# A change to a kernel

A Trainium2 kernel in raw Bass. Each change is traced through the code before it is run; then its result is given, and at the end why.

## The inputs

From the reference program:

~~~python
kernel_name = 'mk_xattn_ffn_d4_seqx_r8_039bb1'
~~~

The reference program's inputs, by name, type and shape:

~~~text
x: float32 [32, 128, 128]
ctx_768: float32 [32, 77, 96]
mask_BxS2_bk0: bool [32, 77]
L0_xattn_q_w: float32 [128, 128]
L0_xattn_q_b: float32 [128]
L0_xattn_kv_w: float32 [96, 256]
L0_xattn_kv_b: float32 [256]
L0_xattn_proj_w: float32 [128, 128]
L0_xattn_proj_b: float32 [128]
L0_ffn_gamma: float32 [128]
L0_ffn_beta: float32 [128]
L0_ffn_Wg: float32 [8, 128]
L0_ffn_bg: float32 [8]
L0_ffn_W1: float32 [8, 512, 128]
L0_ffn_b1: float32 [8, 512]
L0_ffn_W2: float32 [8, 128, 512]
L0_ffn_b2: float32 [8, 128]
L1_xattn_Wq: float32 [128, 1024]
L1_xattn_Wk: float32 [96, 1024]
L1_xattn_Wv: float32 [96, 1024]
L1_xattn_Wo: float32 [1024, 128]
L1_xattn_bo: float32 [128]
L1_ffn_Wg: float32 [128, 24]
L1_ffn_W1: float32 [24, 128, 512]
L1_ffn_b1: float32 [24, 512]
L1_ffn_W2: float32 [24, 512, 128]
L1_ffn_b2: float32 [24, 128]
L1_ffn_ln_hid_w: float32 [4, 512]
L1_ffn_ln_hid_b: float32 [4, 512]
L1_ffn_ln_out_w: float32 [128]
L1_ffn_ln_out_b: float32 [128]
L2_xattn_ln_x_g: float32 [96]
L2_xattn_ln_x_b: float32 [96]
L2_xattn_ln_l_g: float32 [128]
L2_xattn_ln_l_b: float32 [128]
L2_xattn_qn_g: float32 [64]
L2_xattn_kn_g: float32 [64]
L2_xattn_Wq: float32 [128, 128]
L2_xattn_Wkv: float32 [256, 96]
L2_xattn_Wlkv: float32 [256, 128]
L2_xattn_Wo: float32 [128, 128]
L2_xattn_bo: float32 [128]
L2_ffn_router_w: float32 [8, 128]
L2_ffn_w1: float32 [8, 128, 512]
L2_ffn_w2: float32 [8, 512, 128]
L3_xattn_Wq: float32 [128, 512]
L3_xattn_Wk: float32 [96, 512]
L3_xattn_Wv: float32 [96, 512]
L3_xattn_Wo: float32 [512, 128]
L3_xattn_bo: float32 [128]
L3_ffn_Wq: float32 [128, 128]
L3_ffn_bq: float32 [128]
L3_ffn_Wk: float32 [128, 128]
L3_ffn_bk: float32 [128]
L3_ffn_Wv: float32 [128, 128]
L3_ffn_bv: float32 [128]
L3_ffn_Wo: float32 [128, 128]
L3_ffn_bo: float32 [128]
L3_ffn_gW: float32 [128, 8]
L3_ffn_gb: float32 [8]
L3_ffn_W1: float32 [8, 128, 256]
L3_ffn_b1: float32 [8, 256]
L3_ffn_W2: float32 [8, 256, 128]
L3_ffn_b2: float32 [8, 128]
L3_ffn_ln1_g: float32 [128]
L3_ffn_ln1_b: float32 [128]
L3_ffn_ln2_g: float32 [128]
L3_ffn_ln2_b: float32 [128]
~~~

## The kernel

This version passes the check below. Parts that the changes do not touch are left out, as marked.

~~~python
from contextlib import ExitStack
import numpy as np
import concourse.bass as bass
from concourse import mybir
F32 = mybir.dt.float32
U8 = mybir.dt.uint8
U32 = mybir.dt.uint32
ALU = mybir.AluOpType
ACT = mybir.ActivationFunctionType
AX_X = mybir.AxisListType.X
P = 128
NBATCH = 32
NTURN = NBATCH // 4
NKEY = 77
CTX = 96
EPS = 1e-5
class Link:
    def __init__(self, eng, sem, turn, length):
        self.eng, self.sem, self.turn, self.length, self.count = eng, sem, turn, length, 0
# ... lines 20 to 25 left out
class Net:
    def __init__(self, nc, ctx):
        self.nc, self.ctx = nc, ctx
        self.semaphores = []
    def sb(self, name, shape, dt=F32):
        return self.ctx.enter_context(self.nc.sbuf_tensor(name, shape, dt))
    def sem(self, name):
        self.semaphores.append(self.nc.alloc_semaphore(name))
        return self.semaphores[-1]
# ... lines 35 to 41 left out
        for par in range(2):
            body(i * 2 + par, par, i, None)
    for par in range(2):
        body(NTURN - 2 + par, par, NTURN // 2 - 1, par)
def wide_attention_stage(nc, net, spec, w, pre=None, post=None):
# ... lines 47 to 50 left out
    NU, TU = NBATCH * HU, 4 * HU
    with ExitStack() as ctx:
        def sb(n, shape, dt=F32):
            return ctx.enter_context(nc.sbuf_tensor(f"{name}_{n}", shape, dt))
        def sem(n):
            return net.sem(f"{name}_{n}")
        x, ident = net.x, net.ident
        score_ps = net.psum[:, 0:2, :]
        turn_bank, out_bank, proj_bank, prep_bank = net.banks[2:4], net.banks[4], net.banks[5], net.banks[6:8]
# ... lines 60 to 63 left out
        idle = sb("idle", [P, 1])
        xn = [sb(f"xn{i}", [P, 4, P]) for i in range(2)]
        xT = [sb(f"xT{i}", [P, 4 * P]) for i in range(2)]
# ... lines 67 to 90 left out
        J = len(jobs)
# ... lines 92 to 141 left out
                    last = dve.scalar_tensor_tensor(x[:, g, :], got[t % 2][k][:, b, :], pre["routed"].gate[:, k, g:g + 1],
                                                    x[:, g, :], ALU.mult, ALU.add)
# ... lines 144 to 158 left out
                last = dve.tensor_scalar(post["routed"].xn[:, t * 4 + b, :], x[:, t * 4 + b, :], mean_var2[:, b, 0:1],
                                         rstd2[:, b:b + 1], ALU.subtract, ALU.mult)
# ... lines 161 to 220 left out
        def gather(pool, t, bs):
            if t >= 2 and 0 in bs:
                pool.wait_ge(combined, t - 1)
            for b in bs:
                for k in range(2):
                    pool.indirect_dma_start(
                        got[t % 2][k][:, b, :], None, pre["rows"][:, :],
                        bass.IndirectOffsetOnAxis(pre["routed"].read[:, 4 * t + b, k:k + 1], 0),
                        bounds_check=pre["n_rows"] - 1, oob_is_err=False).then_inc(gathered[t % 2], 16)
# ... lines 230 to 305 left out
        block = ctx.enter_context(nc.Block())
        if post and post["fill"]:
            @block.sync
            def _(sp):
                fill_zeros(net, None, sp)
# ... lines 311 to 422 left out
def packed_attention_stage(nc, net, spec, w, later=None):
# ... lines 424 to 428 left out
    with ExitStack() as ctx:
        def sb(n, shape, dt=F32):
            return ctx.enter_context(nc.sbuf_tensor(f"{name}_{n}", shape, dt))
        def sem(n):
            return net.sem(f"{name}_{n}")
        x = net.x
        dst = net.x1 if own else net.x
        ident = net.ident
        score_ps = net.psum[:, 0:4, :]
        turn_bank, out_bank, prep_bank = net.banks[4:6], net.banks[6], net.banks[7]
# ... lines 439 to 441 left out
        idle = sb("idle", [P, 1])
        xn = [sb(f"xn{i}", [P, 4, P]) for i in range(3)]; xT = sb("xT", [P, 4 * P])
# ... lines 444 to 456 left out
        xT_ps, xT_out, k_ps, k_out = sem("xT_ps"), sem("xT_out"), sem("k_ps"), sem("k_out")
# ... lines 458 to 620 left out
        block = ctx.enter_context(nc.Block())
# ... lines 622 to 624 left out
            def _(sp):
                for tile, src in later:
                    sp.dma_start(tile[...], src).then_inc(kept_loaded, 16)
                sp.wait_ge(kept_loaded, 16 * len(later))
# ... lines 629 to 740 left out
def latent_stage(nc, net, spec, w):
# ... lines 742 to 746 left out
    with ExitStack() as ctx:
        def sb(n, shape, dt=F32):
            return ctx.enter_context(nc.sbuf_tensor(f"{name}_{n}", shape, dt))
        def sem(n):
            return net.sem(f"{name}_{n}")
        x, ident, ones_row = net.x, net.ident, net.ones_row
        score_bank, turn_bank, out_bank, proj_bank = net.banks[0:2], net.banks[2], net.banks[3], net.banks[4]
# ... lines 754 to 767 left out
        idle = sb("idle", [P, 1])
        xn = sb("xn", [P, 4, P]); xn2 = [sb(f"xn2{i}", [P, 4, P]) for i in range(2)]
        cn = [sb(f"cn{i}", [NKEY, 4, CTX]) for i in range(2)]
        xT = sb("xT", [P, 4 * P]); cT = sb("cT", [CTX, 4, NKEY])
# ... lines 772 to 782 left out
        loaded, ctx_loaded, constants, mask_ready, chain, moments_ready = (
            sem(n) for n in ("loaded", "ctx_loaded", "constants", "mask_ready", "chain", "moments_ready"))
# ... lines 785 to 796 left out
        J, RAW = len(JOBS), 8
# ... lines 798 to 996 left out
        block = ctx.enter_context(nc.Block())
        @block.sync
        def _(sp):
            sp.dma_start(ctx_tok[:, :, :], w["ctx_tok"]).then_inc(ctx_loaded, 16)
            for dst_ap, src in loads:
                sp.dma_start(dst_ap, src).then_inc(loaded, 16)
# ... lines 1003 to 1134 left out
def dense_moe_stage(nc, net, spec, w):
    name, FF, kind = spec["name"], spec["FF"], spec["kind"]
    E, FC = 8, FF // P
    func = ACT.Gelu if kind == "pre" else ACT.Relu
    post = kind == "post"
    with ExitStack() as ctx:
        def sb(n, shape, dt=F32):
            return ctx.enter_context(nc.sbuf_tensor(f"{name}_{n}", shape, dt))
        def sem(n):
            return net.sem(f"{name}_{n}")
        x, ident, ones_row = net.x, net.ident, net.ones_row
        src = net.x1 if post else net.x
        hid_bank, y_bank, turn_bank, gate_bank = net.banks[0:4], net.banks[4:6], net.banks[6], net.banks[7]
        w1 = sb("w1", [P, E, FF]); w2 = sb("w2", [P, E, FC, P]); b1 = sb("b1", [P, E * FC]); b2 = sb("b2", [E, P])
# ... lines 1149 to 1157 left out
        idle = sb("idle", [P, 1])
        xn = sb("xn", [P, 4, P]); xn2 = sb("xn2", [P, 4, P]); base = sb("base", [P, 4, P])
        xT = [sb(f"xT{i}", [P, 4 * P]) for i in range(2)]
# ... lines 1161 to 1164 left out
        tiles = dict(top=[small["top0"][:, :], small["top1"][:, :]], least=small["least"][:, :],
                     hot=[sb(f"hot{i}", [P, 4, E])[:, :, :] for i in range(2)], left=sb("left", [P, 4, E])[:, :, :])
        gatesT = sb("gatesT", [E, 4 * P]); hT = [sb(f"hT{i}", [P, FC, 4 * P]) for i in range(2)]
        loaded, w1_loaded, w2_loaded, chain = (sem(n) for n in ("loaded", "w1_loaded", "w2_loaded", "chain"))
        var_ready, rstd_ready, normed = sem("var_ready"), sem("rstd_ready"), sem("normed")
        affine_done = sem("affine_done")
        xT_ps, xT_ready, logits_ps = sem("xT_ps"), sem("xT_ready"), sem("logits_ps")
        less_top, exp_done, gates_ready = sem("less_top"), sem("exp_done"), sem("gates_ready")
        gatesT_ps, gatesT_ready, bias_ps, acc_ready = sem("gatesT_ps"), sem("gatesT_ready"), sem("bias_ps"), sem("acc_ready")
        hid_ready, hid_out, y_ready, y_added = sem("hid_ready"), sem("hid_out"), sem("y_ready"), sem("y_added")
# ... lines 1175 to 1359 left out
        block = ctx.enter_context(nc.Block())
        @block.sync
        def _(sp):
            for dst_ap, s in loads:
                sp.dma_start(dst_ap, s).then_inc(loaded, 16)
            sp.dma_start(w1[:, :, :], w["w1"]).then_inc(w1_loaded, 16)
            sp.dma_start(w2[:, :, :, :], w["w2"]).then_inc(w2_loaded, 16)
        @block.gpsimd
        def _(pool):
            pool.wait_ge(loaded, 16 * len(loads))
            def body(t, par, more):
                if more:
                    prep_pool(pool, t + 1)
                if post:
                    finish_pool(pool, t)
            turns(pool, body, lambda t, par: prep_pool(pool, t))
# ... lines 1376 to 1404 left out
        def _(pe):
# ... lines 1406 to 1414 left out
            def first(t, par):
                for part in range(4):
                    prep_pe(pe, t, par, part)
                pe.wait_ge(w1_loaded, 16)
                pe.wait_ge(w2_loaded, 16)
            turns(pe, body, first)
# ... lines 1421 to 1432 stand in the diff
        def sb(n, shape, dt=F32):
            return ctx.enter_context(nc.sbuf_tensor(f"{name}n_{n}", shape, dt))
        def sem(n):
            return net.sem(f"{name}n_{n}")
        x, xn, HALF = net.x, routed.xn, NTURN // 2
        wg = sb("wg", [P, E])
        stats = sb("stats", [P, NBATCH, 6]); mean_var = sb("mean_var", [P, NBATCH, 2]); rstd = sb("rstd", [P, NBATCH])
        xT = [sb(f"xT{i}", [P, 4 * P]) for i in range(2)]
        turn_bank, logit_bank = net.banks[0:2], net.banks[2:4]
        loaded, chain = sem("loaded"), sem("chain")
        var_ready, rstd_ready, normed = sem("var_ready"), sem("rstd_ready"), sem("normed")
        xT_ps, xT_ready, logits_ps = sem("xT_ps"), sem("xT_ready"), sem("logits_ps")
        block = ctx.enter_context(nc.Block())
        @block.sync
        def _(sp):
            sp.dma_start(wg[:, :], wg_dram).then_inc(loaded, 16)
            if fill:
                fill_zeros(net, None, sp)
            sp.wait_ge(loaded, 16)
        @block.gpsimd
        def _(pool):
            if fill:
                fill_zeros(net, pool, None)
            pool.wait_ge(var_ready, 1)
            pool.tensor_tensor(rstd[:, :], rstd[:, :], net.minus_half[:, :], ALU.pow).then_inc(rstd_ready, 1)
# ... lines 1458 to 1479 left out
        def _(act):
            for t in range(NTURN):
                act.wait_ge(xT_ps, t + 1)
                act.copy(xT[t % 2][:, :], turn_bank[t % 2][:, :]).then_inc(xT_ready, 1)
# ... lines 1484 to 1502 left out
def route(nc, net, name, E, capacity, consts, routed, logits):
    grouped = capacity is not None
    with ExitStack() as ctx:
        def sb(n, shape, dt=F32):
            return ctx.enter_context(nc.sbuf_tensor(f"{name}r_{n}", shape, dt))
        def sem(n):
            return net.sem(f"{name}r_{n}")
        B, W = NBATCH, E * NBATCH
# ... lines 1511 to 1514 left out
        top = [sb(f"top{i}", [P, B]) for i in range(2)]
        least = sb("least", [P, B]); gap = sb("gap", [P, 2, B]); total = sb("total", [P, B])
        rank = sb("rank", [P, 2, B]); start = sb("start", [P, 2, B]); keep = sb("keep", [P, 2, B])
        slot = sb("slot", [P, 2, B]); sizes = sb("sizes", [P, E])
        loaded, chain = sem("loaded"), sem("chain")
# ... lines 1520 to 1525 stand in the diff
            return tile[:, :, :].rearrange("p e b -> p (e b)")
        sets = hot if grouped else [left]
        half = W // 2 if grouped else W
        banks = [net.banks[2 * r:2 * r + 2] if grouped else [net.banks[0]] for r in range(len(sets))]
# ... lines 1530 to 1539 stand in the diff
            if grouped:
                act.activation(flat(left), flat(left), ACT.Exp)
            act.activation(gap[:, 0, :], gap[:, 0, :], ACT.Exp).then_inc(exp_done, 1)
        @block.vector
        def _(dve):
# ... lines 1545 to 1600 left out
                                           float(other), None, ALU.add))
# ... lines 1602 to 1607 stand in the diff
            for r, s in enumerate(sets):
                for i, bank in enumerate(banks[r]):
                    at = slice(i * half, (i + 1) * half)
                    pe.matmul(bank[:, 0:half], lower[:, :], flat(s)[:, at], start=True, stop=False)
                    last = pe.matmul(bank[:, 0:half], whole[:, :], flat(count[r])[:, at], start=False, stop=True)
# ... lines 1613 to 1633 stand in the diff
            return ctx.enter_context(nc.sbuf_tensor(f"{name}c_{n}", shape, dt))
        def sem(n):
            return net.sem(f"{name}c_{n}")
        x = net.x
        got = [[sb(f"got{i}{r}", [P, 4, P]) for r in range(2)] for i in range(2)]
        where = [sb(f"where{i}", [P, 4, 2], U32) for i in range(2)]
# ... lines 1640 to 1642 left out
        loaded, staged, chain, used = sem("loaded"), sem("staged"), sem("chain"), sem("used")
        var_ready, rstd_ready = sem("var_ready"), sem("rstd_ready")
        chain2, carried = sem("chain2"), sem("carried")
        gathered = [sem(f"gathered{i}") for i in range(2)]
        LINKS = 7 if final else 2
        block = ctx.enter_context(nc.Block())
        if final:
            @block.sync
            def _(sp):
                sp.dma_start(gain[:, :], final[0]).then_inc(loaded, 16)
                sp.dma_start(offset[:, :], final[1]).then_inc(loaded, 16)
                sp.wait_ge(loaded, 32)
        @block.scalar
        def _(act):
            with act.Fori(0, NTURN // 2) as i:
                for par in range(2):
                    act.wait_ge(gathered[par], i * 8 * 16)
                    act.copy(where[par][:, :, :],
                             routed.read[:, bass.ds((i * 2 + par) * 4, 4), :]).then_inc(staged, 1)
        @block.gpsimd
        def _(pool):
            def gather(par):
                for b in range(4):
                    for r in range(2):
                        pool.indirect_dma_start(
                            got[par][r][:, b, :], None, rows_dram[:, :],
                            bass.IndirectOffsetOnAxis(where[par][:, b, r:r + 1], 0),
                            bounds_check=n_rows - 1, oob_is_err=False).then_inc(gathered[par], 16)
# ... lines 1671 to 1683 left out
        def _(dve):
            if final:
                dve.wait_ge(loaded, 32)
            with dve.Fori(0, NTURN // 2) as i:
                link = Link(dve, chain, i, 2 * LINKS)
                for par in range(2):
# ... lines 1690 to 1704 left out
                    if final:
# ... lines 1706 to 1719 left out
                        link(dve.tensor_tensor(acc[:, :, :], acc[:, :, :],
                                               gain[:, :].unsqueeze(1).to_broadcast(shape), ALU.mult))
                        link(dve.tensor_tensor(acc[:, :, :], acc[:, :, :],
                                               offset[:, :].unsqueeze(1).to_broadcast(shape), ALU.add))
                        tokens = x[:, bass.ds(t * 4, 4), :]
# ... lines 1725 to 1780 stand in the diff
                for n in range(4):
                    h = i * 4 + n
                    for c in range(FC):
                        act.wait_ge(hid_ready, h * FC + c + 1)
                        if c == 0 and n >= 2:
                            act.wait_ge(y_ready, h - 1)
                        elif c == 0:
                            act.wait_ge(y_ready, i * 4)
                        act.activation(hT[n % 2][:, c, :], hid_bank[c][:, :], ACT.Gelu).then_inc(hid_out, 1)
        @block.vector
        def _(dve):
            with dve.Fori(0, NI) as i:
                for n in range(5):
                    if n < 4:
                        h = i * 4 + n
                        dve.wait_ge(xT_ps, h + 1)
                        dve.tensor_copy(xT[n % 2][:, :], turn_bank[n % 2][:, :]).then_inc(xT_ready, 1)
                    if n:
                        h, par = i * 4 + n - 1, (n - 1) % 2
                        dve.wait_ge(y_ready, h + 1)
                        dve.wait_ge(stored[par], 16 * (i * 2 + (n - 1) // 2))
                        dve.tensor_copy(y[par][:, :, :],
                                        y_bank[par][:, :].rearrange("p (q d) -> p q d", q=4)).then_inc(y_out, 1)
        @block.tensor
# ... lines 1805 to 1813 stand in the diff
                pe.wait_ge(xT_ready, h + 1)
                if n % 2 == 0:
                    pe.wait_ge(w_loaded[e], 32 * (i + 1))
                for c in range(FC):
                    pe.wait_ge(hid_out, i * 4 * FC + max(n * FC + c - 3, 0))
                    pe.matmul(hid_bank[c][:, :], w1[e][:, c * P:(c + 1) * P], xT[n % 2][:, :],
                              start=True, stop=True).then_inc(hid_ready, 1)
            def output(i, n):
                h, e = i * 4 + n, n // 2
                pe.wait_ge(hid_out, (h + 1) * FC)
                pe.wait_ge(y_out, i * 4 + max(n - 1, 0))
# ... lines 1825 to 1837 left out
def chunked_moe_stage(nc, net, routed):
    with ExitStack() as part:
        logits = part.enter_context(nc.sbuf_tensor("L2f_logits", [P, 8, NBATCH], F32))
# ... lines 1841 to 1849 stand in the diff
            return ctx.enter_context(nc.sbuf_tensor(f"L1h_{n}", shape, dt))
        def sem(n):
            return net.sem(f"L1h_{n}")
# ... lines 1853 to 1872 stand in the diff
                sp.dma_start(outs[e, :, :, :], hid[n][:, :, :]).then_inc(stored[n], 16)
            for n in range(N):
                load(n, n)
            with sp.Fori(1, E // N) as i:
                for n in range(N):
                    sp.wait_ge(taken[n], i)
                    store((i - 1) * N + n, n)
                    load(i * N + n, n)
            for n in range(N):
                sp.wait_ge(taken[n], E // N)
                store(E - N + n, n)
            for n in range(N):
# ... lines 1885 to 1907 stand in the diff
                for n in range(N):
                    act.wait_ge(xT_ps, i * N + n + 1)
                    act.copy(xT[n % 2][:, :], turn_bank[n % 2][:, 0:Q * P]).then_inc(xT_ready, 1)
        @block.vector
        def _(dve):
            with dve.Fori(0, E // N) as i:
                for n in range(N):
                    dve.wait_ge(stored[n], i * 16)
                    for q in range(Q):
                        dve.wait_ge(hid_ready, (i * N + n) * Q + q + 1)
                        last = dve.tensor_tensor(hid[n][:, q, :], hid_bank[n % 2 * Q + q][:, :], b1[n][:, :], ALU.add)
                    last.then_inc(taken[n], 1)
# ... lines 1920 to 1931 stand in the diff
                              start=True, stop=True).then_inc(hid_ready, 1)
            with pe.Fori(0, E // N) as i:
                turn(i, 0)
                for n in range(N):
                    if n + 1 < N:
                        turn(i, n + 1)
                    hidden(i, n)
def mix_hidden(nc, net, gain_dram, offset_dram, routed, rows_dram, mixed_dram):
    FF = 512
    with ExitStack() as ctx:
        def sb(n, shape, dt=F32):
            return ctx.enter_context(nc.sbuf_tensor(f"L1m_{n}", shape, dt))
        def sem(n):
            return net.sem(f"L1m_{n}")
# ... lines 1946 to 1950 left out
        idle = sb("idle", [P, 1]); pool_idle = sb("pool_idle", [P, 1])
        loaded, read_staged, chain = sem("loaded"), sem("read_staged"), sem("chain")
        scaled, mixed_ready, var_ready, rstd_ready = (
            sem(n) for n in ("scaled", "mixed_ready", "var_ready", "rstd_ready"))
        gained, affine, out_ready, carried = sem("gained"), sem("affine"), sem("out_ready"), sem("carried")
        mixed_by_batch = mixed_dram.rearrange("(b p) f -> b p f", p=P)
        gathered = [[sem(f"gathered{i}{b}") for b in range(4)] for i in range(2)]
        written = [sem(f"written{b}") for b in range(4)]
        block = ctx.enter_context(nc.Block())
        @block.sync
        def _(sp):
            sp.dma_start(gain[:, :], gain_dram).then_inc(loaded, 16)
            sp.dma_start(offset[:, :], offset_dram).then_inc(loaded, 16)
            with sp.Fori(0, NTURN) as t:
                for b in range(4):
                    sp.wait_ge(out_ready, t * 4 + b + 1)
                    sp.dma_start(mixed_by_batch[t * 4 + b, :, :], out[b][:, :]).then_inc(written[b], 16)
            for b in range(4):
                sp.wait_ge(written[b], NTURN * 16)
        @block.gpsimd
        def _(pool):
            def gather(par):
                for b in range(4):
                    for r in range(2):
                        pool.indirect_dma_start(got[par][b][r][:, :], None, rows_dram[:, :],
                                                bass.IndirectOffsetOnAxis(read[par][:, b, r:r + 1], 0),
                                                bounds_check=SLOTS_1, oob_is_err=False).then_inc(gathered[par][b], 16)
# ... lines 1978 to 2010 left out
        def _(dve):
            dve.wait_ge(loaded, 32)
            def body(t, par, pair, final):
# ... lines 2014 to 2026 left out
                for b in range(4):
                    dve.wait_ge(rstd_ready, t * 4 + b + 1)
                    dve.wait_ge(gained, t * 4 + b + 1)
# ... lines 2030 to 2036 stand in the diff
            return ctx.enter_context(nc.sbuf_tensor(f"L1o_{n}", shape, dt))
        def sem(n):
            return net.sem(f"L1o_{n}")
        w2 = [sb(f"w2{i}", [P, FC, P]) for i in range(N)]; b2 = [sb(f"b2{i}", [P, P]) for i in range(N)]
        hid = [sb(f"hid{i}", [P, Q, FF]) for i in range(N)]
        hT = [sb(f"hT{i}", [P, Q, FC, P]) for i in range(2)]; y = [sb(f"y{i}", [P, Q, P]) for i in range(N)]
# ... lines 2043 to 2058 stand in the diff
                sp.dma_start(outs[e, :, :, :], y[n][:, :, :]).then_inc(stored[n], 16)
            for n in range(N):
                load(n, n)
            with sp.Fori(1, E // N) as i:
                for n in range(N):
                    sp.wait_ge(taken[n], i)
                    store((i - 1) * N + n, n)
                    load(i * N + n, n)
            for n in range(N):
                sp.wait_ge(taken[n], E // N)
                store(E - N + n, n)
            for n in range(N):
# ... lines 2071 to 2087 stand in the diff
                for n in range(N):
                    for q in range(Q):
                        act.wait_ge(hT_ps, (i * N + n) * Q + q + 1)
                        act.copy(hT[n % 2][:, q, :, :], turn_bank[n % 2 * Q + q][:, :].rearrange("p (c t) -> p c t", c=FC)
                                 ).then_inc(hT_ready, 1)
        @block.vector
        def _(dve):
            with dve.Fori(0, E // N) as i:
                for n in range(N):
                    dve.wait_ge(stored[n], i * 16)
                    dve.wait_ge(y_ready, i * N + n + 1)
                    dve.tensor_tensor(y[n][:, :, :], y_bank[n % 2][:, 0:Q * P].rearrange("p (q d) -> p q d", q=Q),
                                      b2[n][:, :].unsqueeze(1).to_broadcast([P, Q, P]), ALU.add).then_inc(taken[n], 1)
        @block.tensor
        def _(pe):
# ... lines 2103 to 2109 left out
            def output(i, n):
                pe.wait_ge(loaded[n], 32 * (i + 1))
                pe.wait_ge(hT_ready, (i * N + n + 1) * Q)
                pe.wait_ge(taken[(n - 2) % N], i + (n >= 2))
# ... lines 2114 to 2117 left out
                last.then_inc(y_ready, 1)
            with pe.Fori(0, E // N) as i:
                turn(i, 0)
                for n in range(N):
                    if n + 1 < N:
                        turn(i, n + 1)
# ... lines 2124 to 2133 stand in the diff
        pool.memset(net.zeros[:, :], 0.0).then_inc(net.zeroed, 1)
# ... lines 2135 to 2148 stand in the diff
        net.x = net.sb("x", [P, NBATCH, P])
        net.ident = net.sb("ident", [P, P])
        net.index64 = net.sb("index64", [P, 24])
# ... lines 2152 to 2157 stand in the diff
        net.context = net.sb("context", [CTX, NBATCH, NKEY]); net.diag = net.sb("diag", [P, 4])
        def keep(layer, names, shapes):
            tiles = {k: net.sb(f"{layer}_{k}", shape) for k, shape in shapes.items()}
            return tiles, [(tile, t[names[k]]) for k, tile in tiles.items()]
# ... lines 2162 to 2166 left out
                                     bq="L0_xattn_q_b", bk="L0kb", bv="L0vb"), packed_shapes(CTX))
        w1, later1 = keep("L1x", dict(wqT="L1qT", wkT="L1kT", wv="L1_xattn_Wv", wo="L1o", bo="L1_xattn_bo"), wide_shapes(8))
# ... lines 2169 to 2179 stand in the diff
        loaded = net.sem("start_loaded")
        with nc.Block() as block:
            @block.sync
            def _(sp):
                sp.dma_start(net.x[:, :, :], t["x"]).then_inc(loaded, 16)
                sp.dma_start(net.ident[:, :], t["ident"]).then_inc(loaded, 16)
# ... lines 2186 to 2192 left out
            def _(dve):
                dve.memset(net.ones_row[:, :], 1.0)
                dve.memset(net.minus_half[:, :], -0.5)
                dve.memset(net.plus_half[:, :], 0.5)
        def spec(layer, heads, kind="cross"):
            return dict(name=layer, heads=heads, kind=kind)
        packed_attention_stage(nc, net, spec("L0x", 16), w0, later=later)
        net.release_semaphores()
        if "L0f" in stages:
            dense_moe_stage(nc, net, dict(name="L0f", FF=512, kind="pre"), {k: t["L0f_" + k] for k in (
# ... lines 2203 to 2213 stand in the diff
                net.release_semaphores()
                route(nc, net, "L1f", 24, 86, dict(lower=t["lower32"], whole=t["ones32"], reset=t["reset24"],
# ... lines 2216 to 2218 left out
        names = dict(wq="L2q", wlkv="L2lkv", wkv="L2kv", gamma="L2gamma", lat_g="L2lg", lat_b="L2lb",
                     ctx_g="L2xg", ctx_b="L2xb", ctx_tok="ctx_tok", mask="mask", wo="L2o", bo="L2_xattn_bo")
# ... lines 2221 to 2227 stand in the diff
        net.release_semaphores()
        if "L3f" in stages:
            with ExitStack() as part:
                net.x1 = part.enter_context(nc.sbuf_tensor("x1", [P, NBATCH, P], F32))
# ... lines 2232 to 2235 left out
        stored = net.sem("stored")
        with nc.Block() as block:
            @block.sync
            def _(sp):
                sp.dma_start(out, net.x[:, :, :]).then_inc(stored, 16)
                sp.wait_ge(stored, 16)
def constants():
# ... lines 2243 to 2247 left out
    c["ones"] = np.ones((P, P), np.float32)
    c["lower32"] = c["lower"] * (group[:, None] == group[None, :])
    c["ones32"] = (group[:, None] == group[None, :]).astype(np.float32)
    for e in (8, 24):
# ... lines 2252 to 2258 stand in the diff
    a = {"x": i["x"].transpose(1, 0, 2), "ctxT": i["ctx_768"].transpose(2, 0, 1)}
# ... lines 2260 to 2323 left out
~~~

## The check

Each version is built for the chip and then run in the instruction-level simulator with its race detector on. The run must end, and the outputs must be finite and agree with the reference within bounds. A version can fail by a data race, a semaphore race, a deadlock, NaN or inf, wrong values, a read of memory that it has not written, or a refusal by the build. The simulator fills memory that was never written with NaN and refuses most reads of bytes that still belong to an earlier tile. The race detector takes semaphore waits and drains, with what follows from them, as order. Queue order serves between TensorE's matmuls and transposes, except in the row-tile case below; on another engine it does not order a compute instruction's write after an earlier compute instruction's read, whatever the distance. It also counts as data races, when nothing orders them, two engines on one PSUM bank and 32-partition quadrant, reads included; two matmuls from different row tiles of one tiling mode into one bank and quadrant; and two Pool instructions in which different Q7 cores both read or both write the same 16 partitions, the cores being counted from each operand's start partition. A wait on an engine's compute instruction covers its earlier compute instructions. Most reads of SBUF or PSUM bytes last written under another tensor's name are refused, padding included.

## Change 1, to the kernel above

~~~diff
--- before.py
+++ after.py
@@ -1421,12 +1421,14 @@
 SLOTS_1 = 24 * 384
 SLOTS_2 = 2 * NBATCH * P
 class Routed:
-    def __init__(self, nc, ctx, name):
+    def __init__(self, nc, ctx, name, tiles):
         def sb(n, shape, dt=F32):
             return ctx.enter_context(nc.sbuf_tensor(f"{name}_{n}", shape, dt))
+        self.tiles = tiles
         self.xn = sb("xn_all", [P, NBATCH, P])
         self.gate = sb("gate", [P, 2, NBATCH])
         self.write = sb("slot_write", [P, NBATCH, 2], U32)
+        self.token_of = sb("token_of", [P, tiles], U32)
         self.read = sb("slot_read", [P, NBATCH, 2], U32)
 def norm_and_logits(nc, net, name, E, wg_dram, routed, logits, fill=False):
     with ExitStack() as ctx:
@@ -1520,6 +1522,14 @@
         less_top, exp_done, counts_ready, ranks_ps = (
             sem("less_top"), sem("exp_done"), sem("counts_ready"), sem("ranks_ps"))
         shape = [P, B, E]
+        H, CHUNKS = routed.tiles, 4
+        BC = B // CHUNKS
+        low = sb("low", [P, B, 2, P]); high = sb("high", [P, B, 2, H])
+        part_of = sb("part_of", [P, B, 2], U32); tile_of = sb("tile_of", [P, B, 2], U32)
+        part_f = sb("part_f", [P, B, 2]); tile_f = sb("tile_f", [P, B, 2])
+        found, high_ready, low_ready, tokens_ps, kept = (
+            sem("found"), sem("high_ready"), sem("low_ready"), sem("tokens_ps"), sem("kept"))
+        token_bank = net.banks[4]
         def by_token(tile):
             return tile[:, :, :].rearrange("p e b -> p b e")
         def flat(tile):
@@ -1530,10 +1540,12 @@
         block = ctx.enter_context(nc.Block())
         @block.sync
         def _(sp):
+            sp.dma_start(net.xn_rows.rearrange("(b p) d -> p b d", p=P), routed.xn[:, :, :]).then_inc(kept, 16)
             for dst_ap, s in ((lower[:, :], consts["lower"]), (whole[:, :], consts["whole"]),
                               (reset[:, :, :], consts["reset"]), (base[:, :], consts["base"])):
                 sp.dma_start(dst_ap, s).then_inc(loaded, 16)
             sp.wait_ge(loaded, 64)
+            sp.wait_ge(kept, 16)
         @block.scalar
         def _(act):
             act.wait_ge(less_top, 1)
@@ -1602,6 +1614,28 @@
             else:
                 link(dve.tensor_copy(routed.write[:, :, :].rearrange("p b r -> p r b"), slot[:, :, :]))
                 link(dve.tensor_copy(routed.read[:, :, :].rearrange("p b r -> p r b"), slot[:, :, :]))
+            dve.tensor_scalar(tile_of[:, :, :], routed.write[:, :, :], 7, None, ALU.logical_shift_right)
+            link(dve.tensor_scalar(part_of[:, :, :], routed.write[:, :, :], P - 1, None, ALU.bitwise_and))
+            dve.tensor_copy(tile_f[:, :, :], tile_of[:, :, :])
+            link(dve.tensor_copy(part_f[:, :, :], part_of[:, :, :]))
+            for c in range(CHUNKS):
+                bs = slice(c * BC, (c + 1) * BC)
+                dve.tensor_tensor(high[:, bs, :, :], net.iota[:, 0:H].unsqueeze(1).unsqueeze(1).to_broadcast([P, BC, 2, H]),
+                                  tile_f[:, bs, :].unsqueeze(3).to_broadcast([P, BC, 2, H]),
+                                  ALU.is_equal).then_inc(found, 1)
+                dve.tensor_tensor(low[:, bs, :, :], net.iota[:, :].unsqueeze(1).unsqueeze(1).to_broadcast([P, BC, 2, P]),
+                                  part_f[:, bs, :].unsqueeze(3).to_broadcast([P, BC, 2, P]),
+                                  ALU.is_equal).then_inc(low_ready, 1)
+            dve.wait_ge(tokens_ps, 1)
+            dve.tensor_copy(routed.token_of[:, :], token_bank[:, 0:H])
+        @block.gpsimd
+        def _(pool):
+            for c in range(CHUNKS):
+                bs = slice(c * BC, (c + 1) * BC)
+                pool.wait_ge(found, c + 1)
+                pool.tensor_tensor(high[:, bs, :, :], high[:, bs, :, :],
+                                   net.ids[:, bs].unsqueeze(2).unsqueeze(3).to_broadcast([P, BC, 2, H]),
+                                   ALU.mult).then_inc(high_ready, 1)
         @block.tensor
         def _(pe):
             pe.wait_ge(counts_ready, 1)
@@ -1613,21 +1647,17 @@
             if not grouped:
                 last = pe.matmul(net.banks[1][:, 0:E], whole[:, :], sizes[:, :], start=True, stop=True)
             last.then_inc(ranks_ps, 1)
+            for b in range(B):
+                if b % BC == 0:
+                    pe.wait_ge(low_ready, b // BC + 1)
+                    pe.wait_ge(high_ready, b // BC + 1)
+                for r in range(2):
+                    last = pe.matmul(token_bank[:, 0:H], low[:, b, r, :], high[:, b, r, :],
+                                     start=(b == 0 and r == 0), stop=(b == B - 1 and r == 1))
+            last.then_inc(tokens_ps, 1)
 def carry_wait(pool, net, idle, carried, before):
     pool.wait_ge(carried, before)
     pool.tensor_tensor(idle[:, :], net.plus_half[:, 0:1], net.plus_half[:, 0:1], ALU.mult).then_inc(carried, 1)
-def scatter_rows(nc, net, name, routed, slots_dram, n_slots):
-    with ExitStack() as ctx:
-        written = net.sem(f"{name}s_written")
-        block = ctx.enter_context(nc.Block())
-        @block.gpsimd
-        def _(pool):
-            for g in range(NBATCH):
-                for r in range(2):
-                    pool.indirect_dma_start(
-                        slots_dram[:, :], bass.IndirectOffsetOnAxis(routed.write[:, g, r:r + 1], 0),
-                        routed.xn[:, g, :], None, bounds_check=n_slots - 1, oob_is_err=False).then_inc(written, 16)
-            pool.wait_ge(written, NBATCH * 2 * 16)
 def combine_rows(nc, net, name, routed, rows_dram, n_rows, final):
     with ExitStack() as ctx:
         def sb(n, shape, dt=F32):
@@ -1725,56 +1755,51 @@
                         dve.tensor_tensor(tokens, tokens, acc[:, :, :], ALU.add).then_inc(chain2, 1)
                         dve.wait_ge(chain2, t + 1)
                 link.end()
-def chunk_experts(nc, net, w1_dram, w2_dram, slots_dram, rows_dram):
-    E, FC = 8, 4
+def gather_tile(pool, net, routed, tile, out):
+    return pool.indirect_dma_start(out, None, net.xn_rows[:, :],
+                                   bass.IndirectOffsetOnAxis(routed.token_of[:, tile:tile + 1], 0),
+                                   bounds_check=NBATCH * P - 1, oob_is_err=False)
+def chunk_experts(nc, net, w1_dram, w2_dram, routed, rows_dram):
+    E, FC, N = 8, 4, 4
     with ExitStack() as ctx:
         def sb(n, shape, dt=F32):
             return ctx.enter_context(nc.sbuf_tensor(f"L2e_{n}", shape, dt))
         def sem(n):
             return net.sem(f"L2e_{n}")
         w1 = [sb(f"w1{i}", [P, FC * P]) for i in range(2)]; w2 = [sb(f"w2{i}", [P, FC, P]) for i in range(2)]
-        rows = [sb(f"rows{i}", [P, 4, P]) for i in range(2)]; xT = [sb(f"xT{i}", [P, 4 * P]) for i in range(2)]
+        rows = [sb(f"rows{i}", [P, 4, P]) for i in range(N)]; xT = [sb(f"xT{i}", [P, 4 * P]) for i in range(2)]
         hT = [sb(f"hT{i}", [P, FC, 4 * P]) for i in range(2)]; y = [sb(f"y{i}", [P, 4, P]) for i in range(2)]
         hid_bank, y_bank, turn_bank = net.banks[0:4], net.banks[4:6], net.banks[6:8]
         w_loaded = [sem(f"w_loaded{i}") for i in range(2)]
-        rows_loaded = [sem(f"rows_loaded{i}") for i in range(2)]
+        gathered = [sem(f"gathered{i}") for i in range(N)]
         stored = [sem(f"stored{i}") for i in range(2)]
         xT_ps, xT_ready, hid_ready, hid_out, y_ready, y_out = (
             sem(n) for n in ("xT_ps", "xT_ready", "hid_ready", "hid_out", "y_ready", "y_out"))
-        slots = slots_dram.rearrange("(h p q) d -> h p q d", p=P, q=4)
-        outs = rows_dram.rearrange("(h p q) d -> h p q d", p=P, q=4)
+        outs = rows_dram.rearrange("(h q p) d -> h p q d", p=P, q=4)
         NI = E // 2
         block = ctx.enter_context(nc.Block())
         @block.sync
         def _(sp):
-            def load_rows(h, par):
-                sp.dma_start(rows[par][:, :, :], slots[h, :, :, :]).then_inc(rows_loaded[par], 16)
-            def load_weights(i, e):
-                sp.dma_start(w1[e][:, :], w1_dram[:, i * 2 + e, :]).then_inc(w_loaded[e], 16)
-                sp.dma_start(w2[e][:, :, :], w2_dram[:, i * 2 + e, :, :]).then_inc(w_loaded[e], 16)
-            def load_ahead(i, n, more):
-                sp.wait_ge(xT_ps, i * 4 + n + 1)
-                load_rows(i * 4 + n + 2, n % 2)
-                if more and n % 2:
-                    sp.wait_ge(y_ready, i * 4 + n + 1)
-                    load_weights(i + 1, n // 2)
-            load_rows(0, 0)
-            load_weights(0, 0)
-            load_rows(1, 1)
-            load_weights(0, 1)
-            with sp.Fori(0, NI - 1) as i:
-                for n in range(4):
-                    load_ahead(i, n, True)
-            for n in range(2):
-                load_ahead(NI - 1, n, False)
+            def load_weights(e):
+                sp.dma_start(w1[e % 2][:, :], w1_dram[:, e, :]).then_inc(w_loaded[e % 2], 16)
+                sp.dma_start(w2[e % 2][:, :, :], w2_dram[:, e, :, :]).then_inc(w_loaded[e % 2], 16)
+            load_weights(0)
+            load_weights(1)
+            for h in range(2 * E):
+                if h % 2 == 0 and 4 <= h:
+                    sp.wait_ge(y_ready, h - 2)
+                    load_weights(h // 2)
+                sp.wait_ge(y_out, h + 1)
+                sp.dma_start(outs[h, :, :, :], y[h % 2][:, :, :]).then_inc(stored[h % 2], 16)
+            for par in range(2):
+                sp.wait_ge(stored[par], E * 16)
         @block.gpsimd
         def _(pool):
-            with pool.Fori(0, NI) as i:
-                for n in range(4):
-                    pool.wait_ge(y_out, i * 4 + n + 1)
-                    pool.dma_start(outs[i * 4 + n, :, :, :], y[n % 2][:, :, :]).then_inc(stored[n % 2], 16)
-            for par in range(2):
-                pool.wait_ge(stored[par], NI * 2 * 16)
+            for h in range(2 * E):
+                if h >= N:
+                    pool.wait_ge(xT_ps, h - N + 1)
+                for q in range(4):
+                    gather_tile(pool, net, routed, 4 * h + q, rows[h % N][:, q, :]).then_inc(gathered[h % N], 16)
         @block.scalar
         def _(act):
             with act.Fori(0, NI) as i:
@@ -1805,9 +1830,9 @@
         def _(pe):
             def turn(i, n):
                 h = i * 4 + n
-                pe.wait_ge(rows_loaded[n % 2], 16 * (i * 2 + n // 2 + 1))
+                pe.wait_ge(gathered[n], 64 * (i + 1))
                 for q in range(4):
-                    last = pe.transpose(turn_bank[n % 2][:, q * P:(q + 1) * P], rows[n % 2][:, q, :], net.ident[:, :])
+                    last = pe.transpose(turn_bank[n % 2][:, q * P:(q + 1) * P], rows[n][:, q, :], net.ident[:, :])
                 last.then_inc(xT_ps, 1)
             def hidden(i, n):
                 h, e = i * 4 + n, n // 2
@@ -1841,9 +1866,8 @@
         norm_and_logits(nc, net, "L2f", 8, net.t["L2f_wg"], routed, logits)
         route(nc, net, "L2f", 8, None, dict(lower=net.t["lower"], whole=net.t["ones"], reset=net.t["reset8"],
                                             base=net.t["base8"]), routed, logits)
-    scatter_rows(nc, net, "L2f", routed, net.slots2, SLOTS_2)
-    chunk_experts(nc, net, net.t["L2f_w1"], net.t["L2f_w2"], net.slots2, net.rows2)
-def hidden_experts(nc, net, w1_dram, b1_dram, slots_dram, rows_dram, routed, ids_dram, token_of):
+    chunk_experts(nc, net, net.t["L2f_w1"], net.t["L2f_w2"], routed, net.rows2)
+def hidden_experts(nc, net, w1_dram, b1_dram, routed, rows_dram):
     E, FF, Q, N = 24, 512, 3, 4
     with ExitStack() as ctx:
         def sb(n, shape, dt=F32):
@@ -1853,20 +1877,14 @@
         w1 = [sb(f"w1{i}", [P, FF]) for i in range(N)]; b1 = [sb(f"b1{i}", [P, FF]) for i in range(N)]
         rows = [sb(f"rows{i}", [P, Q, P]) for i in range(N)]; xT = [sb(f"xT{i}", [P, Q * P]) for i in range(2)]
         hid = [sb(f"hid{i}", [P, Q, FF]) for i in range(N)]
-        ids = sb("ids", [P, NBATCH], U32); id_now = [sb(f"id_now{i}", [P, 4], U32) for i in range(2)]
-        where = [sb(f"where{i}", [P, 4, 2], U32) for i in range(2)]; idle = sb("idle", [P, 1])
         hid_bank, turn_bank = net.banks[0:6], net.banks[6:8]
-        ids_loaded, staged, carried, listed = sem("ids_loaded"), sem("staged"), sem("carried"), [sem(f"listed{i}") for i in range(2)]
-        loaded, stored, taken = ([sem(f"{n}{i}") for i in range(N)] for n in ("loaded", "stored", "taken"))
+        loaded, stored, taken, gathered = ([sem(f"{n}{i}") for i in range(N)] for n in ("loaded", "stored", "taken", "gathered"))
         xT_ps, xT_ready, hid_ready = (sem(n) for n in ("xT_ps", "xT_ready", "hid_ready"))
-        slots = slots_dram.rearrange("(e p q) d -> e p q d", p=P, q=Q)
-        outs = rows_dram[0:SLOTS_1, :].rearrange("(e p q) f -> e p q f", p=P, q=Q)
+        outs = rows_dram[0:SLOTS_1, :].rearrange("(e q p) f -> e p q f", p=P, q=Q)
         block = ctx.enter_context(nc.Block())
         @block.sync
         def _(sp):
-            sp.dma_start(ids[:, :], ids_dram).then_inc(ids_loaded, 16)
             def load(e, n):
-                sp.dma_start(rows[n][:, :, :], slots[e, :, :, :]).then_inc(loaded[n], 16)
                 sp.dma_start(w1[n][:, :], w1_dram[:, e, :]).then_inc(loaded[n], 16)
                 sp.dma_start(b1[n][:, :], b1_dram[bass.ds(e, 1), :].to_broadcast([P, FF])).then_inc(loaded[n], 16)
             def store(e, n):
@@ -1885,23 +1903,11 @@
                 sp.wait_ge(stored[n], E // N * 16)
         @block.gpsimd
         def _(pool):
-            pool.wait_ge(ids_loaded, 16)
-            with pool.Fori(0, NTURN // 2) as i:
-                for par in range(2):
-                    t = i * 2 + par
-                    pool.wait_ge(listed[par], i * 8 * 16)
-                    pool.tensor_copy(id_now[par][:, :], ids[:, bass.ds(t * 4, 4)])
-                    pool.tensor_copy(where[par][:, :, :], routed.write[:, bass.ds(t * 4, 4), :]).then_inc(staged, 1)
-                    pool.wait_ge(staged, t + 1)
-                    carry_wait(pool, net, idle, carried, t)
-                    for b in range(4):
-                        for r in range(2):
-                            pool.indirect_dma_start(
-                                token_of[:, :], bass.IndirectOffsetOnAxis(where[par][:, b, r:r + 1], 0),
-                                id_now[par][:, b:b + 1], None, bounds_check=SLOTS_1 - 1,
-                                oob_is_err=False).then_inc(listed[par], 16)
-            for par in range(2):
-                pool.wait_ge(listed[par], NTURN // 2 * 8 * 16)
+            for e in range(E):
+                if e >= N:
+                    pool.wait_ge(xT_ps, e - N + 1)
+                for q in range(Q):
+                    gather_tile(pool, net, routed, Q * e + q, rows[e % N][:, q, :]).then_inc(gathered[e % N], 16)
         @block.scalar
         def _(act):
             with act.Fori(0, E // N) as i:
@@ -1920,12 +1926,13 @@
         @block.tensor
         def _(pe):
             def turn(i, n):
-                pe.wait_ge(loaded[n], 48 * (i + 1))
+                pe.wait_ge(gathered[n], 48 * (i + 1))
                 for q in range(Q):
                     last = pe.transpose(turn_bank[n % 2][:, q * P:(q + 1) * P], rows[n][:, q, :], net.ident[:, :])
                 last.then_inc(xT_ps, 1)
             def hidden(i, n):
                 pe.wait_ge(xT_ready, i * N + n + 1)
+                pe.wait_ge(loaded[n], 32 * (i + 1))
                 pe.wait_ge(taken[(n - 2) % N], i + (n >= 2))
                 for q in range(Q):
                     pe.matmul(hid_bank[n % 2 * Q + q][:, :], xT[n % 2][:, q * P:(q + 1) * P], w1[n][:, :],
@@ -2030,7 +2037,7 @@
                     dve.scalar_tensor_tensor(mixed[b][:, :], mixed[b][:, :], rstd[:, b:b + 1], offset[:, :],
                                              ALU.mult, ALU.add).then_inc(affine, 1)
             over_turns(dve, body)
-def output_experts(nc, net, w2_dram, b2_dram, mixed_dram, token_of, rows_dram):
+def output_experts(nc, net, w2_dram, b2_dram, mixed_dram, routed, rows_dram):
     E, FF, Q, FC, N = 24, 512, 3, 4, 4
     with ExitStack() as ctx:
         def sb(n, shape, dt=F32):
@@ -2043,16 +2050,12 @@
         turn_bank, y_bank = net.banks[0:6], net.banks[6:8]
         loaded, stored, taken = ([sem(f"{n}{i}") for i in range(N)] for n in ("loaded", "stored", "taken"))
         hT_ps, hT_ready, y_ready = (sem(n) for n in ("hT_ps", "hT_ready", "y_ready"))
-        who = [sb(f"who{i}", [P, Q], U32) for i in range(N)]; idle = sb("idle", [P, 1])
-        who_loaded, gathered = ([sem(f"{n}{i}") for i in range(N)] for n in ("who_loaded", "gathered"))
-        carried = sem("carried")
-        lists = token_of.rearrange("(e p q) o -> e p (q o)", p=P, q=Q)
-        outs = rows_dram[0:SLOTS_1, :].rearrange("(e p q) d -> e p q d", p=P, q=Q)
+        gathered = [sem(f"gathered{i}") for i in range(N)]
+        outs = rows_dram[0:SLOTS_1, :].rearrange("(e q p) d -> e p q d", p=P, q=Q)
         block = ctx.enter_context(nc.Block())
         @block.sync
         def _(sp):
             def load(e, n):
-                sp.dma_start(who[n][:, :], lists[e, :, :]).then_inc(who_loaded[n], 16)
                 sp.dma_start(w2[n][:, :, :], w2_dram[:, e, :, :]).then_inc(loaded[n], 16)
                 sp.dma_start(b2[n][:, :], b2_dram[bass.ds(e, 1), :].to_broadcast([P, P])).then_inc(loaded[n], 16)
             def store(e, n):
@@ -2071,17 +2074,13 @@
                 sp.wait_ge(stored[n], E // N * 16)
         @block.gpsimd
         def _(pool):
-            def gather(n):
+            for e in range(E):
+                if e >= N:
+                    pool.wait_ge(taken[e % N], e // N)
                 for q in range(Q):
-                    pool.indirect_dma_start(hid[n][:, q, :], None, mixed_dram[:, :],
-                                            bass.IndirectOffsetOnAxis(who[n][:, q:q + 1], 0),
-                                            bounds_check=NBATCH * P - 1, oob_is_err=False).then_inc(gathered[n], 16)
-            with pool.Fori(0, E // N) as i:
-                for n in range(N):
-                    pool.wait_ge(who_loaded[n], 16 * (i + 1))
-                    pool.wait_ge(taken[n], i)
-                    carry_wait(pool, net, idle, carried, i * N + n)
-                    gather(n)
+                    pool.indirect_dma_start(hid[e % N][:, q, :], None, mixed_dram[:, :],
+                                            bass.IndirectOffsetOnAxis(routed.token_of[:, Q * e + q:Q * e + q + 1], 0),
+                                            bounds_check=NBATCH * P - 1, oob_is_err=False).then_inc(gathered[e % N], 16)
         @block.scalar
         def _(act):
             with act.Fori(0, E // N) as i:
@@ -2124,10 +2123,9 @@
                     output(i, n)
 def capacity_moe_stage(nc, net, routed):
     t = net.t
-    scatter_rows(nc, net, "L1f", routed, net.slots1, SLOTS_1)
-    hidden_experts(nc, net, t["L1f_w1"], t["L1f_b1"], net.slots1, net.hidden1, routed, t["token_ids"], net.token_of)
+    hidden_experts(nc, net, t["L1f_w1"], t["L1f_b1"], routed, net.hidden1)
     mix_hidden(nc, net, t["L1f_gain"], t["L1f_offset"], routed, net.hidden1, net.mixed1)
-    output_experts(nc, net, t["L1f_w2"], t["L1f_b2"], net.mixed1, net.token_of, net.rows1)
+    output_experts(nc, net, t["L1f_w2"], t["L1f_b2"], net.mixed1, routed, net.rows1)
     combine_rows(nc, net, "L1f", routed, net.rows1, SLOTS_1 + 1, (t["L1f_out_w"], t["L1f_out_b"]))
 def fill_zeros(net, pool, sp):
     if pool is not None:
@@ -2135,14 +2133,9 @@
         pool.wait_ge(net.zeroed, 1)
     if sp is not None:
         sp.wait_ge(net.zeroed, 1)
-        slots = net.slots1.rearrange("(a p r) d -> a p (r d)", a=12, p=P)
-        for a in range(12):
-            sp.dma_start(slots[a, :, :], net.zeros[:, :]).then_inc(net.filled, 16)
-        sp.dma_start(net.token_of.rearrange("(p r) o -> p (r o)", p=P),
-                     net.zeros[:, 0:SLOTS_1 // P].bitcast(U32)).then_inc(net.filled, 16)
         sp.dma_start(net.hidden1[SLOTS_1:SLOTS_1 + 1, :], net.zeros[0:1, 0:512]).then_inc(net.filled, 16)
         sp.dma_start(net.rows1[SLOTS_1:SLOTS_1 + 1, :], net.zeros[0:1, 0:P]).then_inc(net.filled, 16)
-        sp.wait_ge(net.filled, 240)
+        sp.wait_ge(net.filled, 32)
 def build(nc, t, out, stages):
     with ExitStack() as ctx:
         net = Net(nc, ctx)
@@ -2152,6 +2145,7 @@
         net.ones_row = net.sb("ones_row", [1, P])
         net.minus_half = net.sb("minus_half", [P, NBATCH])
         net.plus_half = net.sb("plus_half", [P, NBATCH])
+        net.iota = net.sb("iota", [P, P]); net.ids = net.sb("ids", [P, NBATCH])
         net.psum = ctx.enter_context(nc.psum_tensor("banks", [P, 8, 512], F32))
         net.banks = [net.psum[:, i, :] for i in range(8)]
         net.t = t
@@ -2169,11 +2163,9 @@
         w3, later3 = keep("L3x", dict(wqT="L3qT", wkT="L3kT", wv="L3_xattn_Wv", wo="L3o", bo="L3_xattn_bo"), wide_shapes(4))
         ws, laters = keep("L3s", {k: "L3s_" + k for k in packed_shapes(P)}, packed_shapes(P))
         gate1, laterg = keep("L1f", dict(wg="L1f_wg"), dict(wg=[P, 24]))
-        later = later1 + laterg + later3 + laters
-        net.slots2 = nc.dram_tensor("slots2", (SLOTS_2, P), F32).ap()
-        net.slots1 = nc.dram_tensor("slots1", (SLOTS_1, P), F32).ap()
+        later = later1 + laterg + later3 + laters + [(net.iota, t["iota"]), (net.ids, t["token_ids"])]
+        net.xn_rows = nc.dram_tensor("xn_rows", (NBATCH * P, P), F32).ap()
         net.hidden1 = nc.dram_tensor("hidden1", (SLOTS_1 + 1, 512), F32).ap()
-        net.token_of = nc.dram_tensor("token_of", (SLOTS_1, 1), U32).ap()
         net.mixed1 = nc.dram_tensor("mixed1", (NBATCH * P, 512), F32).ap()
         net.rows1 = nc.dram_tensor("rows1", (SLOTS_1 + 1, P), F32).ap()
         net.rows2 = nc.dram_tensor("rows2", (SLOTS_2, P), F32).ap()
@@ -2203,11 +2195,11 @@
                 "w1", "w2", "b1", "b2", "wg", "bg", "g_col", "b_col")})
         net.release_semaphores()
         with ExitStack() as part:
-            routed = Routed(nc, part, "L1f")
+            routed = Routed(nc, part, "L1f", SLOTS_1 // P)
             with ExitStack() as upto:
                 logits = upto.enter_context(nc.sbuf_tensor("L1f_logits", [P, 24, NBATCH], F32))
                 with ExitStack() as within:
-                    net.zeros = within.enter_context(nc.sbuf_tensor("L1f_zeros", [P, SLOTS_1 // 12], F32))
+                    net.zeros = within.enter_context(nc.sbuf_tensor("L1f_zeros", [1, 512], F32))
                     net.zeroed, net.filled = net.sem("L1f_zeroed"), net.sem("L1f_filled")
                     wide_attention_stage(nc, net, spec("L1x", 16), w1,
                                          post=dict(E=24, wg=gate1["wg"], routed=routed, logits=logits, fill=True))
@@ -2221,7 +2213,7 @@
         latent_stage(nc, net, spec("L2x", 2, "latent"), {k: t[v] for k, v in names.items()})
         net.release_semaphores()
         with ExitStack() as part:
-            routed = Routed(nc, part, "L2f")
+            routed = Routed(nc, part, "L2f", SLOTS_2 // P)
             chunked_moe_stage(nc, net, routed)
             net.release_semaphores()
             wide_attention_stage(nc, net, spec("L3x", 8), w3, pre=dict(routed=routed, rows=net.rows2, n_rows=SLOTS_2))
@@ -2252,7 +2244,8 @@
         c[f"reset{e}"] = np.broadcast_to((np.arange(NBATCH) > 0).astype(np.float32), (P, e, NBATCH))
     c["base8"] = np.zeros((P, 8), np.float32)
     c["base24"] = (np.arange(24)[None, :] * 384 + group[:, None] * 86).astype(np.float32)
-    c["token_ids"] = (np.arange(NBATCH)[None, :] * P + p[:, None]).astype(np.uint32)
+    c["token_ids"] = (np.arange(NBATCH)[None, :] * P + p[:, None]).astype(np.float32)
+    c["iota"] = np.broadcast_to(np.arange(P, dtype=np.float32), (P, P))
     c["index64"] = np.broadcast_to(np.arange(24, dtype=np.float32) - 64, (P, 24))
     return c
 def layouts(i):
~~~

### Trace

**Step 1. The diff, hunk by hunk.**
- `Routed` takes `tiles` and gains `token_of` [P, tiles] U32.
- `route` gains `low`, `high`, `part_of`, `tile_of`, `part_f`, `tile_f`, five semaphores and `token_bank = net.banks[4]`. Sync stores `routed.xn` to `net.xn_rows`, DVE builds one-hot tiles, Pool multiplies by `net.ids`, and PE adds 64 matmuls.
- `scatter_rows` is removed.
- `chunk_experts`: rows are gathered by Pool into four buffers, stores move from Pool to Sync, Sync's loop over weights is rewritten, and `outs` becomes `(h q p)`.
- `hidden_experts`: gathers replace row loads, the id lists go, and the `loaded` counts change from 48 to 32.
- `output_experts`: indices come from `routed.token_of`.
- `fill_zeros` keeps two DMAs and waits for 32. `zeros` is [1, 512].
- `build` and `constants` add `iota`, float `ids` and `xn_rows`.

**Step 2. Slot decoding in `route`.** `tile_of` is slot >> 7 and `part_of` is slot & 127. The vector engine's raw-bit mode makes shifts and AND exact on U32 streams (the Trainium skill, "DVE: scalar operands, raw-bit mode, write accounting and state across instructions"). `tile_of` and `part_of` are followed by a `link`, as are `tile_f` and `part_f`; a wait on the second covers the first. The `link` on `routed.write` precedes them in the ungrouped branch; the grouped branch is partly left out. Slot 9215 gives tile 71, part 127. A dropped slot of 9216 or more gives tile at least 72, outside `iota[:, 0:72]`, so it contributes zero. Closed.

**Step 3. Operand shapes.** `high[:, bs, :, :]` is [128, 8, 2, 72] and `low[:, bs, :, :]` is [128, 8, 2, 128]. Each input has three free dimensions: `iota` with steps 0, 0, 1, `tile_f` with steps 2, 1, 0, and `ids` with steps 1, 0, 0. Pool touches only SBUF. These fit three-dimensional patterns.

**Step 4. One-hot ordering.** For c=0 DVE raises `found` to 1, Pool waits 1, multiplies and raises `high_ready` to 1. DVE raises `low_ready` to 1. PE at b=0 waits 1 and 1, at b=8 waits 2 and 2, at b=24 waits 4 and 4. Chunks are disjoint and written once. Could the accumulation be lost? Only b=0, r=0 has `start`, and bank 4 holds no other group in the shown lines (rank banks are 0 to 3). DVE waits `tokens_ps` 1 before reading. Each filled cell gets one id up to 4095; empty cells get 0, a valid row. Closed.

**Step 5. `xn_rows`.** The row is b*128+p, which matches `token_ids`. Sync waits `kept` 16 before its block ends, and gathers come in a later block. The second layer rewrites `xn_rows`; by then PE has waited `gathered[n]` up to 48*6 = 288, the full count for every gather. Closed.

**Step 6. `hidden_experts`.** Gather e=4 waits `xT_ps` 1, raised by turn 0, the last reader of `rows[0]`. Gather e=23 waits 20, the turn of e=19. PE waits 48, 96, ..., 288, and no new gather on a buffer is issued before the earlier full count is consumed. `loaded[n]` receives two DMAs per use, matching `32 * (i + 1)`, and DVE's read of `b1` follows `hid_ready`, hence PE's wait. Slot (3e+q)*128+p matches `(e q p)`. Closed.

**Step 7. `output_experts` and fill.** `taken[n]` reaching e//N follows DVE's use of y, after PE's last read of that expert's data. Indices match the new layout. `filled` gets 2*16 = 32, equal to the wait, and `zeros[0:1, 0:512]` is fully memset. Closed.

**Step 8. `chunk_experts`, rows and y.** Gather h=4 waits `xT_ps` 1 and h=15 waits 12. PE waits 64 to 256 on `gathered[n]`. DVE for h=2 waits `stored[0]` 16, for h=15 `stored[1]` 112; both match the earlier stores of that parity. No byte is reused early.

**Step 9. `chunk_experts`, Sync's single stream.** Sync now does both:
`sp.wait_ge(y_ready, h - 2)` / `load_weights(h // 2)` and then `sp.wait_ge(y_out, h + 1)`.
By hand: weights 0 and 1 load up front. h=0 to 3 wait `y_out` 1 to 4. h=4 waits `y_ready` 2, loads weights 2, then waits `y_out` 5. h=5 waits `y_out` 6. Only at h=6 are weights 3 loaded, after `y_ready` 4.
PE at i=1, n=2 is h=6, and `hidden` waits `w_loaded[1]` for 32*2 = 64, which is weights 3. So weights 3 arrive only after `y_out` 6, the copy of the output of h=5. Does PE issue `hidden(1, 2)` before `output(1, 1)`? The calling loop is among the lines left out, so the printed waits must be weighed.

**Step 10. What the waits say of PE's order.** `hidden` waits `i * 4 * FC + max(n * FC + c - 3, 0)`. At h=6, c=0 this is 16+5 = 21, so only the first piece of h=5 need be evacuated. If `output(1, 1)` came first it would already have waited `hid_out` 24, and every one of these per-bank waits (21, 22, 23, 24) would be idle. ScalarE's two `hT` buffers and its `y_ready` wait of h-1 also allow gelu of h=6 before the output of h=5. DVE's five-trip loop handles xT of n and then y of n-1. All three fit a PE order of `hidden(n)`, then `output(n-1)`.

**Step 11. The cycle under that order.** PE at `hidden(1, 2)` needs `w_loaded[1]` 64. Sync gives it only after `y_out` 6. DVE gives `y_out` 6 only after `y_ready` 6. PE gives `y_ready` 6 in `output(1, 1)`, behind `hidden(1, 2)`. Nothing breaks this. The old code was free of it: Sync loaded the second weights at i+1 after `y_ready` i*4+4, and stores sat on Pool, off the load stream. Is the first lap safe? Yes, weights 0 and 1 are preloaded. h=4 is safe if each lap drains its outputs, since `y_out` 4 then needs only lap 0. Under a serial order, hidden then output, h=6 would also run.

**Step 12. Space.** `low` adds 32 KiB and `high` 18 KiB per partition in `route`, but many tensors there are left out, so no total can be formed. `zeros` shrinks by 3 KiB.

**Step 13. Weighing.** Index arithmetic, gathers and buffers close. The leading fault is the coupling of weight prefetch to stores on Sync in `chunk_experts`. With the software-pipelined PE order implied by the waits, it stops on every schedule at chunk 6. The remaining doubt is the unseen PE loop, with a smaller one for space. The forecast is a deadlock.

Verdict before the run: it deadlocks (chance of passing: 35 in 100).

### Result

The version deadlocked.

~~~text
DeadlockException: Deadlock detected!
simulate(): machine quiescent with 5 timeline(s) still parked — deadlock:
  Core 0: DVE waits for PE, PE waits for SP, SP waits for DVE.
  The program has branches, so an instruction said to be still to come may never run.
  Core 0: DVE is stuck at I-15288 (EventSemaphore, just before kernel.py:1827): L2e_y_ready (Sem131) is 5 and must be >= 6. PE I-15383 (Matmult, kernel.py:1852) adds 1 on each pass of its loop, and PE is stuck in that loop at I-15394; 3 more instructions would add to it.
  Core 0: PE is stuck at I-15394 (RegisterAlu, just before kernel.py:1844): L2e_w_loaded1 (Sem120) is 32 and must be >= 64. SP I-14924 (DMACopy, kernel.py:1784) would add 16, but comes 1 instruction after I-14922, where SP is stuck; 5 more instructions would add to it.
  Core 0: SP is stuck at I-14922 (DMACopy, kernel.py:1793): L2e_y_out (Sem132) is 5 and must be >= 6. DVE I-15282 (TensorCopy, kernel.py:1827) adds 1 on each pass of its loop, and DVE is stuck in that loop at I-15288; 3 more instructions would add to it.
  Core 0: ACT is stuck at I-15222 (EventSemaphore, just before kernel.py:1814): L2e_hid_ready (Sem129) is 24 and must be >= 25. PE I-15333 (Matmult, kernel.py:1844) adds 1 on each pass of its loop, and PE is stuck in that loop at I-15394; 15 more instructions would add to it.
  Core 0: PL is stuck at I-15103 (RegisterMove, just before kernel.py:1759): L2e_xT_ps (Sem127) is 7 and must be >= 8. PE I-15321 (Matmult, kernel.py:1835) adds 1 on each pass of its loop, and PE is stuck in that loop at I-15394; 3 more instructions would add to it.
~~~

## Trying a fix

Step 11 found this cycle: SP holds `L2e_y_out` at 5 of 6, DVE `L2e_y_ready` at 5 of 6, PE `L2e_w_loaded1` at 32 of 64. ACT and PL only wait behind PE. A repair must issue each weight load one store earlier, still behind its buffer's last reader.

~~~diff
--- before.py
+++ after.py
@@ -1787,7 +1787,7 @@
             load_weights(1)
             for h in range(2 * E):
-                if h % 2 == 0 and 4 <= h:
-                    sp.wait_ge(y_ready, h - 2)
-                    load_weights(h // 2)
+                if h % 2 == 1 and 3 <= h < 2 * E - 1:
+                    sp.wait_ge(y_ready, h - 1)
+                    load_weights((h + 1) // 2)
                 sp.wait_ge(y_out, h + 1)
                 sp.dma_start(outs[h, :, :, :], y[h % 2][:, :, :]).then_inc(stored[h % 2], 16)
~~~

Loads of weights 2 to 7 move to h = 3, 5, ..., 13. Weights 3 now precede the wait for `y_out` 6 and follow `y_ready` 4, after the last matmul on weights 1. The preceding store needs only `y_out` 5, which the run reached. Each `w_loaded` semaphore still receives 32 per use, 128 in all, and space is unchanged. The remaining risk is a race or a value fault in the later blocks that the deadlock hid. Chance of passing: 86 in 100.

The patched version passed the check.

The run confirms that the ring is gone and that no race or wrong value lay behind it in the simulator; the patched version was not run on a chip. The patch cures the fault, gives up nothing of the change and adds no order: `y_out` h already implies `y_ready` h - 1. "must issue each weight load one store earlier" is too strong: weights 2 had loaded in the failing run, and moving the stores to another queue could also serve.

## Why change 1 failed

The code decides the case: a wait holds back everything later on its engine, so a load that stands after a store's wait inherits all that the store depends on. Before the change the load stream waited only on PE's `xT_ps` and `y_ready`, never on DVE's `y_out`. A chip would hang too, since the semaphore waits themselves form the cycle.

The trace in hindsight. Steps 9 to 11 decided it, and their ring and counts hold. The PE order was inferred from waits because the calling loop is left out; the message settles it, with PE held before the matmuls of h=6 while the output of h=5 is not yet issued. Step 12 "`zeros` shrinks by 3 KiB" is false: SLOTS_1 // 12 is 768 floats, 3072 bytes, against 2048 now, so 1 KiB. Step 4's "written once" holds for `low` but not for `high`: DVE writes each chunk of `high` and Pool rewrites it in place, ordered by `found`, so nothing fails there. Step 12's open space doubt is settled, as the failing version and the patched version were both built and run.

To carry over. When stores are moved onto the queue that prefetches weights, find for each load the last store wait ahead of it, and check that the consumer of that load does not stand, in its own stream, before the work that store waits for.
